# A change to a kernel

A Trainium2 kernel in raw Bass. Each change is traced through the code before it is run; then its result is given, and at the end why.

## The inputs

From the reference program:

~~~python
kernel_name = 'mk_perceiver_d2_seqx_r8_da69f1'
~~~

The reference program's inputs, by name, type and shape:

~~~text
x: float32 [2, 128, 128]
ctx_1024: float32 [2, 2048, 128]
mask_Bx1xSxS2_ff0: float32 [2, 1, 128, 2048]
L0_xattn_wq: float32 [128, 16, 8]
L0_xattn_wk: float32 [128, 16, 8]
L0_xattn_wv: float32 [128, 16, 8]
L0_xattn_wo: float32 [16, 8, 128]
L0_attn_W_dq: float32 [64, 128]
L0_attn_W_uq: float32 [128, 64]
L0_attn_W_dkv: float32 [64, 128]
L0_attn_W_uk: float32 [128, 64]
L0_attn_W_uv: float32 [128, 64]
L0_attn_W_o: float32 [128, 128]
L0_ffn_W: float32 [8, 128, 128]
L0_ffn_b: float32 [8, 128]
L0_ffn_logits: float32 [8]
L0_ffn_u: float32 [8]
L1_xattn_Wq: float32 [128, 128]
L1_xattn_Wk: float32 [128, 128]
L1_xattn_Wv: float32 [128, 128]
L1_xattn_Wo: float32 [128, 128]
L1_xattn_bo: float32 [128]
L1_attn_attn_w: float32 [384, 128]
L1_attn_attn_b: float32 [384]
L1_attn_out_w: float32 [128, 128]
L1_attn_out_b: float32 [128]
L1_ffn_router_weight: float32 [16, 128]
L1_ffn_e_bias: float32 [16]
L1_ffn_gate_w: float32 [16, 64, 128]
L1_ffn_up_w: float32 [16, 64, 128]
L1_ffn_down_w: float32 [16, 128, 64]
L1_ffn_sh_gate_w: float32 [128, 128]
L1_ffn_sh_up_w: float32 [128, 128]
L1_ffn_sh_down_w: float32 [128, 128]
~~~

## The kernel

This version passes the check below. Parts that the changes do not touch are left out, as marked.

~~~python
from contextlib import ExitStack
import numpy as np
import concourse.bass as bass
from concourse import mybir
F32 = mybir.dt.float32
BF16 = mybir.dt.bfloat16
U16 = mybir.dt.uint16
U32 = mybir.dt.uint32
I32 = mybir.dt.int32
ALU = mybir.AluOpType
ACT = mybir.ActivationFunctionType
AX = mybir.AxisListType
P = 128
B = 2
H = 16
HD = P // H
SK = 2048
NP = H // 2
NN = NP * B
KB = SK // P
PARTS = 3
# ... lines 22 to 26 left out
VP = 32
U = 4
E = 16
FB = E * 64 // P
FB1 = FB + 1
GROUPS = 4
SCALE = float(HD) ** -0.5
BIG = 3.0e38
BIGHALF = 2.0e38
EPS = 1e-5
ROUTED_SCALE = 2.5
# ... lines 38 to 53 stand in the diff
def perceiver_kernel(nc, packA, packB, packC, packR, packM, ffnW, ffnb, mask, ctxT, selq_d, rep_d, out):
    with ExitStack() as ctx:
        def sb(name, shape, dt=F32):
            return ctx.enter_context(nc.sbuf_tensor(name, shape, dt))
        sems = {}
        def S(name):
            if name not in sems:
                sems[name] = ctx.enter_context(nc.semaphore(name))
            return sems[name]
        bank = ctx.enter_context(nc.psum_tensor("bank", [P, 8, 512], F32))
        kscr = nc.dram_tensor("k_scratch", (2, B, PARTS, H, HD, SK), BF16, kind="Internal").ap()
        wA = sb("wA", [P, PK_A_W])
        wB = sb("wB", [P, PK_B_W])
        wC = sb("wC", [64, PK_C_W])
# ... lines 68 to 71 left out
        selq = sb("selq", [P, PARTS * NP * P], BF16)
        rep = sb("rep", [E, FB * P])
        ident_b = sb("ident_b", [P, P], BF16)
        two_ident = sb("two_ident", [P, 2, P])
# ... lines 76 to 78 left out
        kpair = [sb(f"kpair{i}", [P, SK], BF16) for i in range(U)]
        vpair = [sb(f"vpair{i}", [P, KB, VP]) for i in range(2)]
        q_f = sb("q_f", [P, B * P])
# ... lines 82 to 98 left out
        y0 = sb("y0", [P, B])
        yt = sb("yt", [P, B])
# ... lines 101 to 110 stand in the diff
        o_flat = sb("o_flat", [P, B, 512])
        s_mx = sb("s_mx", [P, 8, 4])
        s_rec = sb("s_rec", [P, B, H])
        att = sb("att", [P, B, P])
        attT = sb("attT", [P, B * P])
        w_g = sb("w_g", [P, P])
        w_gT = sb("w_gT", [P, P])
        k_effT = sb("k_effT", [64, P])
        v_eff = sb("v_eff", [64, P])
        wk_eff = sb("wk_eff", [P, P])
        wv_eff = sb("wv_eff", [P, P])
        gum = sb("gum", [1, 64])
# ... lines 123 to 125 left out
        flag_f = sb("flag_f", [P, 2])
        flag_i = sb("flag_i", [1, 1], I32)
        ones_col = sb("ones_col", [P, 1])
# ... lines 129 to 149 left out
        def B_(k, w=P):
            return wB[:, PK_B[k]:PK_B[k] + w]
        def C_(k):
            return wC[:, PK_C[k]:PK_C[k] + P]
        def R_(k, w=P):
            return wR[0:1, PK_R[k]:PK_R[k] + w]
        ident = A_("ident")
        ones_row = R_("ones")
        sel_o = B_("sel_o", 18).rearrange("p (a c) -> p a c", a=2)
        WK = [A_("wk0"), B_("wk1")]
        WV = [A_("wv0"), B_("wv1")]
        WQ = [A_("wq0"), B_("wq1")]
        WO = [A_("wo0"), B_("wo1")]
# ... lines 163 to 171 stand in the diff
            sp.dma_start(wA[:, :], packA).then_inc(S("in_A"), 16)
# ... lines 173 to 185 stand in the diff
                                     kparts[:, kp, b * SK:(b + 1) * SK]).then_inc(S(f"k_stored{b}"), 16)
            def load_k(l, p, b, u):
                for a in range(2):
                    row = a * HOFF
                    for kp in range(PARTS):
                        times = K_TIMES[kp]
                        src = kscr[l, b, kp, bass.ds(p * 2 + a, 1), :, :].rearrange("h d t -> (h d) t")
                        src = src.unsqueeze(0).to_broadcast([times, HD, SK])
                        sp.dma_start(kpair[u][row:row + times * HD, :], src).then_inc(S(f"k_loaded{u}"), 16)
                        row += times * HD
            def cross_k(l):
                for b in range(B):
                    sp.wait_ge(S(f"k_stored{b}"), 16 * PARTS * (l + 1))
                for n in range(3):
# ... lines 200 to 205 stand in the diff
                        load_k(l, i * 2 + (u + 3) // 2, (u + 3) % B, (u + 3) % U)
                sp.wait_ge(S("b_done"), 8 * (NN * l + 12))
                load_k(l, NP - 1, 1, 3)
            store_k(0)
            sp.wait_ge(S("k_ones"), U)
            cross_k(0)
            sp.dma_start(wM[:, :], packM).then_inc(S("in_M"), 16)
            sp.dma_start(rep[:, :], rep_d).then_inc(S("in_M"), 16)
            store_k(1)
            sp.wait_ge(S("idx"), 1)
            idx = sp.value_load(gidx[0:1, 0:1], min_val=0, max_val=7)
            sp.dma_start(wsel[:, :], ffnW[bass.ds(idx, 1), :, :]).then_inc(S("in_sel"), 16)
            sp.dma_start(bsel[:, :], ffnb[bass.ds(idx, 1), :]).then_inc(S("in_sel"), 16)
            cross_k(1)
            sp.wait_ge(S("y_ready"), 2)
            sp.dma_start(out.rearrange("b t d -> t b d"), x).then_inc(S("out_done"), 16)
            sp.wait_ge(S("out_done"), 16)
        @block.gpsimd
        def _(pool):
# ... lines 225 to 237 stand in the diff
            def prep_k(l, c):
                pool.wait_ge(S("k_mid"), 8 * l + c + 1)
                cols = slice(c * 512, (c + 1) * 512)
                pool.tensor_tensor(kparts[:, 2, cols], k_rest[c % 2][:, :], kparts[:, 1, cols], ALU.subtract) \
                    .then_inc(S("k_low"), 1)
            def cross_v(l):
                pool.wait_ge(S("v_copied"), 8 * (l + 1))
# ... lines 245 to 250 left out
                with pool.Fori(0, 4) as i:
                    for u in range(U):
                        W = KB * VW
                        src = vl[:, bass.ds(i * (U * W) + u * W, W)].rearrange("p (k w) -> p k w", w=VW)
                        one(i * U + u, src, u)
            def causal(l):
                for w in range(8):
                    pool.wait_ge(S("s_copied"), 8 * l + w + 1)
                    v = s_sb[:, w, :].rearrange("p (h k) -> p h k", h=4)
# ... lines 260 to 271 stand in the diff
            pool.wait_ge(S("v_pair"), NN)
# ... lines 273 to 285 stand in the diff
            norm("n5")
            for f in range(FB):
                pool.wait_ge(S("f_inner"), f + 1)
                pool.wait_ge(S("f_weight"), f // 2 + 1)
                pool.tensor_tensor(f_h[:, f, :], f_h[:, f, :], f_c[:, f, :], ALU.mult).then_inc(S("f_scaled"), 1)
        @block.scalar
        def _(act):
# ... lines 293 to 298 left out
            def copy(dst, src, scale=1.0):
                return act.activation(dst, src, ACT.Copy, scale=scale)
            def prep_k(l, c):
                k = 8 * l + c
                act.wait_ge(S("k_proj"), k + 1)
                if l and c % 4 == 0:
                    act.wait_ge(S(f"k_stored{c // 4}"), 16 * PARTS)
                copy(kparts[:, 0, c * 512:(c + 1) * 512], bank[:, k_bank(l, c), :]).then_inc(S("k_high"), 1)
            def prep_v(l, c):
                act.wait_ge(S("v_proj"), 8 * l + c + 1)
                b, kb = c // 4, (c % 4) * 4
                copy(v_all[l][:, :, b, kb:kb + 4, 0:16].rearrange("p a k w -> p k a w"),
                     bank[:, v_bank(l, c), :].rearrange("p (k a w) -> p k a w", k=4, a=NP)).then_inc(S("v_copied"), 1)
            def norm(ph):
                act.wait_ge(S(f"{ph}_xnTp"), 1)
                copy(xnT[:, :], bank[:, 0, 0:256]).then_inc(S(f"{ph}_xnT"), 1)
            def query(l):
                act.wait_ge(S("q_proj"), l + 1)
                copy(q_f[:, :], bank[:, 1, 0:256], SCALE).then_inc(S("q_f"), 1)
                act.wait_ge(S("q_f"), l + 1)
                copy(q_parts[:, 0, :], q_f[:, :]).then_inc(S("q_high"), 1)
            def cross(l):
# ... lines 321 to 330 left out
                def take_o(n, u):
                    act.wait_ge(S("pv_done"), n * 4 + (C_PV + 4 * g0))
                    copy(o_sb[(u + 1) % 2][:, :], bank[:, 7, 0:256]).then_inc(S("o_taken"), 1)
# ... lines 334 to 360 left out
                with act.Fori(0, 3) as i:
                    for v in range(1, U + 1):
                        body(i * U + v, v, True, True)
                for v in range(1, U):
                    n = 12 + v
                    body(n, v, n + 3 < NN, n + 1 < NN, n - 14 if n >= 14 else None)
# ... lines 367 to 375 stand in the diff
                copy(v32[:, :, :, 0:HD], bank[:, 3, 0:256].rearrange("p (b h d) -> p b h d", b=B, d=HD)) \
# ... lines 377 to 385 stand in the diff
                    copy(pT[:, w, :], bank[:, w % 2, :]).then_inc(S("p_copied1"), 1)
# ... lines 387 to 394 stand in the diff
                        p_copy(w - 5)
# ... lines 396 to 402 stand in the diff
            act.wait_ge(S("in_R"), 16)
            link(act.activation(gum[:, 0:8], R_("u", 8), ACT.Ln))
            act.activation(gum[:, 8:16], gum[:, 0:8], ACT.Ln, scale=-1.0).then_inc(S("gum_ln"), 1)
            act.wait_ge(S("gum_shift"), 1)
# ... lines 407 to 432 stand in the diff
            norm("n5")
            act.wait_ge(S("r_logits"), 1)
# ... lines 435 to 443 left out
            copy(combT[:, :], bank[0:E, 2, 0:256]).then_inc(S("combT"), 1)
# ... lines 445 to 451 left out
        def _(dve):
# ... lines 453 to 463 left out
            V.memset(ones_col[:, :], 1.0).then_inc(S("exp_done"), C_EXP)
            V.memset(r_gs[:, :, :], -BIG).then_inc(S("o_div"), C_DIV)
# ... lines 466 to 472 stand in the diff
                for b in range(B):
# ... lines 474 to 481 stand in the diff
                link(V.tensor_scalar(yt[:, :], yt[:, :], -0.5, 1.5, ALU.mult, ALU.add))
                link(V.tensor_tensor(rstd[:, :], yt[:, :], y0[:, :], ALU.mult))
# ... lines 484 to 489 stand in the diff
                dve.wait_ge(S("k_high"), k + 1)
                if k >= 2:
                    dve.wait_ge(S("k_low"), k - 1)
                V.tensor_tensor(k_rest[c % 2][:, :], bank[:, k_bank(l, c), :], kparts[:, 0, cols], ALU.subtract) \
                    .then_inc(S("k_rest1"), 1)
                dve.wait_ge(S("k_rest1"), k + 1)
                V.tensor_copy(kparts[:, 1, cols], k_rest[c % 2][:, :]).then_inc(S("k_mid"), 1)
            def query(l):
                dve.wait_ge(S("q_high"), l + 1)
                link(V.tensor_tensor(q_rest[:, :], q_f[:, :], q_parts[:, 0, :], ALU.subtract))
                link(V.tensor_copy(q_parts[:, 1, :], q_rest[:, :]))
                V.tensor_tensor(q_parts[:, 2, :], q_rest[:, :], q_parts[:, 1, :], ALU.subtract) \
                    .then_inc(S("q_split"), 1)
            def cross(l):
# ... lines 504 to 509 left out
                def rows(n, u):
# ... lines 511 to 519 left out
                def divide(n, off, b):
                    ps = bank[:, 6, 256:256 + 18].rearrange("p (a c) -> p a c", a=2)
                    dve.wait_ge(S("o_heads"), n + 16 * l)
                    V.reciprocal(o_rec[:, :], ps[:, :, HD]).then_inc(S("o_rec"), 1)
# ... lines 524 to 537 left out
                for n in range(3):
                    for w in range(4):
                        maxima(n, n, w)
                    if n < 2:
                        rows(n, n)
                with dve.Fori(0, 3) as i:
                    for v in range(1, U + 1):
                        body(i * U + v, v, i, True, True)
                for v in range(1, U):
                    n = 12 + v
# ... lines 548 to 555 stand in the diff
                link(last)
# ... lines 557 to 571 stand in the diff
                        .then_inc(S("s_max"), 1)
                def s_sub(w):
                    dve.wait_ge(S("s_max"), 8 * l + w + 1)
                    v = s_sb[:, w, :].rearrange("p (h k) -> p h k", h=4)
                    V.tensor_tensor(v, v, s_mx[:, w, :].unsqueeze(2).to_broadcast([P, 4, P]), ALU.subtract) \
                        .then_inc(S("s_sub"), 1)
                def p_copy(w):
                    dve.wait_ge(S("p_trans"), 8 * l + w + 1)
                    V.tensor_copy(pT[:, w, :], bank[:, w % 2, :]).then_inc(S("p_copied0"), 1)
# ... lines 581 to 589 stand in the diff
                    dve.wait_ge(S("o_back"), 2 * l + b + 1)
                    o = bank[:, 5 + b, :].rearrange("p (h w) -> p h w", w=VP)
                    link(V.reciprocal(s_rec[:, b, :], o[:, :, HD]))
                    V.tensor_tensor(att[:, b, :].rearrange("p (h d) -> p h d", h=H), o[:, :, 0:HD],
                                    s_rec[:, b, :].unsqueeze(2).to_broadcast([P, H, HD]), ALU.mult) \
                        .then_inc(S("att"), 1)
                dve.wait_ge(S("att"), 2 * l + 2)
                if l == 0:
                    link(V.tensor_tensor(x[:, :, :], att[:, :, :], x[:, :, :], ALU.add))
                else:
                    dve.wait_ge(S("att_out"), 1)
                    link(V.tensor_tensor(x[:, :, :], bank[:, 4, 0:256].rearrange("p (b d) -> p b d", b=B), x[:, :, :],
                                         ALU.add))
            dve.wait_ge(S("in_R"), 16)
# ... lines 604 to 646 stand in the diff
            self_attention(1)
            norm("n5")
            dve.wait_ge(S("r_exp"), 1)
            link(V.tensor_scalar(r_e[:, :, :], r_e[:, :, :], 1.0, None, ALU.add))
            link(V.reciprocal(r_sc[:, :, :], r_e[:, :, :]))
            link(V.tensor_tensor(r_scb[:, :, :], r_sc[:, :, :],
                                 bank[:, 1, 64:64 + E].unsqueeze(1).to_broadcast([P, B, E]), ALU.add))
            g4 = r_scb[:, :, :].rearrange("p b (g k) -> p (b g) k", k=4)
            V.tensor_tensor(r_six[:, :, 0:3], g4[:, :, 0:3], g4[:, :, 1:4], ALU.add)
            V.tensor_tensor(r_six[:, :, 3:5], g4[:, :, 0:2], g4[:, :, 2:4], ALU.add)
# ... lines 657 to 683 left out
            V.tensor_tensor(comb[:, :, :], r_mr2[:, :, :], r_sum[:, :].unsqueeze(2).to_broadcast([P, B, E]),
                            ALU.mult).then_inc(S("comb"), 1)
            for f in range(FB1 + 1):
                if f < FB1:
# ... lines 688 to 690 left out
                    V.scalar_tensor_tensor(f_a[:, f % 2, :], f_t[:, f, :], 1.0, bank[:, 3 + f % 4, 0:256],
                                           ALU.add, ALU.mult).then_inc(S("f_silu"), 1)
# ... lines 693 to 697 left out
            for b in range(B):
                dve.wait_ge(S("down_done"), 1)
                V.tensor_tensor(x[:, b, :], bank[:, b, 0:P], x[:, b, :], ALU.add).then_inc(S("y_ready"), 1)
        @block.tensor
        def _(pe):
            T = nc.tensor
            def mm(out_, lhsT, rhs, start=True, stop=True, **kw):
                return T.matmul(out_, lhsT=lhsT, rhs=rhs, start=start, stop=stop, **kw)
            def prep_k(l, c):
# ... lines 707 to 719 stand in the diff
                last.then_inc(S("v_proj"), 1)
            def norm(ph):
                for b in range(B):
                    pe.wait_ge(S(f"{ph}_xn"), b + 1)
                    last = T.transpose(bank[:, 0, b * P:(b + 1) * P], xn[:, b, :], ident)
                last.then_inc(S(f"{ph}_xnTp"), 1)
                pe.wait_ge(S(f"{ph}_xnT"), 1)
            def query(l):
                mm(bank[:, 1, 0:256], WQ[l], xnT[:, :]).then_inc(S("q_proj"), 1)
            def cross(l, masked):
                g0 = NN * l
                def put(p_off, b, done, extra=None):
# ... lines 732 to 737 left out
                    last.then_inc(S(done), 1)
# ... lines 739 to 743 left out
                def a_unit(n, u, w):
                    if w == 0:
                        pe.wait_ge(S("qm_put"), n + (g0 + 1))
                        pe.wait_ge(S(f"k_loaded{u % U}"), (n - u % U) * 24 + 96 * (g0 // U + 1))
# ... lines 748 to 825 left out
                for k in range(4):
# ... lines 827 to 835 left out
                    if k < 3:
                        m, w = ahead[2 * k + 1]
                        a_unit(m, m, w)
                pe.wait_ge(S("qm_put"), g0 + 4)
                put_exp(1, p_of(0, 1), 1)
                with pe.Fori(0, 3) as i:
                    for v in range(1, U + 1):
                        body(i * U + v, v, i, True, True, True)
                for v in range(1, U):
                    n = 12 + v
# ... lines 846 to 848 left out
            def cross_out(l):
                pe.wait_ge(S("o_div"), 16 * (l + 1) + C_DIV)
                pe.wait_ge(S("max_done"), 4 * NN * (l + 1))
                if l == 0:
                    pe.wait_ge(S("k_rest1"), 8 + 3)
                for b in range(B):
# ... lines 855 to 888 stand in the diff
                        pe.wait_ge(S(f"p_copied{w % 2}"), 4 * l + w // 2)
                    for h in range(4):
                        last = T.transpose(bank[:, w % 2, h * P:(h + 1) * P], s_sb[:, w, h * P:(h + 1) * P], ident)
                    last.then_inc(S("p_trans"), 1)
                def values(w):
# ... lines 894 to 900 stand in the diff
                    pe.wait_ge(S("o_flat"), 2 * l + b + 1)
                    for g in range(4):
# ... lines 903 to 914 stand in the diff
                        transposes(w - 4)
                        if w >= 5:
# ... lines 917 to 920 left out
                if l:
                    pe.wait_ge(S("att"), 4)
                    for b in range(B):
                        last = T.transpose(bank[:, 3, b * P:(b + 1) * P], att[:, b, :], ident)
                    last.then_inc(S("attT_p"), 1)
                    pe.wait_ge(S("attT"), 1)
                    for b in range(B):
                        mm(bank[:, 4, b * P:(b + 1) * P], attT[:, b * P:(b + 1) * P], B_("aoT"), stop=False)
                        last = mm(bank[:, 4, b * P:(b + 1) * P], ones_row, R_("bout"), start=False)
                    last.then_inc(S("att_out"), 1)
            pe.wait_ge(S("in_A"), 16)
# ... lines 932 to 955 stand in the diff
            pe.wait_ge(S("m_zero"), 2)
            pe.wait_ge(S("v_copied"), 8)
            pe.wait_ge(S("idents"), 1)
            entries = pe.value_load(flag_i[0:1, 0:1], min_val=0, max_val=P * B * SK)
            with pe.If(entries > 0):
                cross(0, True)
# ... lines 962 to 984 stand in the diff
            cross_out(1)
            norm("n4")
            self_attention(1)
            norm("n5")
            for b in range(B):
                mm(bank[:, 1, b * E:(b + 1) * E], xnT[:, b * P:(b + 1) * P], B_("router", E))
            mm(bank[:, 1, 64:64 + E], ones_row, R_("ebias", E)).then_inc(S("r_logits"), 1)
# ... lines 992 to 1032 left out
def constants():
    one = np.uint16(0x3F80)
    selq = np.zeros((P, PARTS, NP, P), np.uint16)
    for h in range(H):
        for s, (_, qp) in enumerate(SLOTS):
            for d in range(HD):
                selq[h * HD + d, qp, h // 2, (h % 2) * HOFF + s * HD + d] = one
    sel_o = np.zeros((P, 2, 9), np.float32)
    for t in range(4):
        for a in range(2):
            for d in range(HD):
# ... lines 1044 to 1060 stand in the diff
                            f["L0_xattn_wv"].reshape(P, P), f["L0_xattn_wo"].reshape(P, P), ident], axis=1)
    aw = f["L1_attn_attn_w"].reshape(H, 3, HD, P)
    ab = f["L1_attn_attn_b"].reshape(H, 3, HD)
    aq, ak, av = (aw[:, i].reshape(P, P).T for i in range(3))
# ... lines 1065 to 1071 stand in the diff
                            f["L1_ffn_e_bias"], np.ones(P, np.float32)])[None, :]
    down = np.concatenate([f["L1_ffn_down_w"].transpose(0, 2, 1).reshape(E * 64, P), f["L1_ffn_sh_down_w"].T], axis=0)
    packM = np.concatenate([f["L1_ffn_gate_w"].reshape(E * 64, P).T, f["L1_ffn_sh_gate_w"].T,
                            f["L1_ffn_up_w"].reshape(E * 64, P).T, f["L1_ffn_sh_up_w"].T,
                            down.reshape(FB1, P, P).transpose(1, 0, 2).reshape(P, FB1 * P)], axis=1)
    ctxT = f["ctx_1024"].reshape(B * SK, P).T
    ins = dict(packA=packA, packB=packB, packC=packC, packR=packR, packM=packM, ffnW=f["L0_ffn_W"], ffnb=f["L0_ffn_b"],
               mask=f["mask_Bx1xSxS2_ff0"], ctxT=ctxT, selq_d=selq, rep_d=rep)
# ... lines 1080 to 1089 left out
~~~

## The check

Each version is built for the chip and then run in the instruction-level simulator with its race detector on. The run must end, and the outputs must be finite and agree with the reference within bounds. A version can fail by a data race, a semaphore race, a deadlock, NaN or inf, wrong values, a read of memory that it has not written, or a refusal by the build. The simulator fills memory that was never written with NaN and refuses most reads of bytes that still belong to an earlier tile. The race detector takes semaphore waits and drains, with what follows from them, as order. Queue order serves between TensorE's matmuls and transposes, except in the row-tile case below; on another engine it does not order a compute instruction's write after an earlier compute instruction's read, whatever the distance. It also counts as data races, when nothing orders them, two engines on one PSUM bank and 32-partition quadrant, reads included; two matmuls from different row tiles of one tiling mode into one bank and quadrant; and two Pool instructions in which different Q7 cores both read or both write the same 16 partitions, the cores being counted from each operand's start partition. A wait on an engine's compute instruction covers its earlier compute instructions. Most reads of SBUF or PSUM bytes last written under another tensor's name are refused, padding included.

## Change 1, to the kernel above

~~~diff
--- before.py
+++ after.py
@@ -38,16 +38,16 @@
 PK_A = dict(x=0, wq0=256, wk0=384, wv0=512, wo0=640, ident=768)
 PK_A_W = 896
 PK_B = dict(wk1=0, wv1=128, wq1=256, wo1=384, w_oT=512, w_uv=640, w_uk=704, aq=768, ak=896, av=1024,
-            aoT=1152, router=1280, hsel=1296, sel_o=1300, bq=1318, bk=1319)
-PK_B_W = 1320
+            aoT=1152, router=1280, hsel=1296, qsel=1300, sel_o=1304, bq=1322, bk=1323)
+PK_B_W = 1324
 PK_C = dict(w_dq=0, w_uqT=128, w_dkv=256)
 PK_C_W = 384
 PK_R = dict(u=0, logits=8, bo1=16, bv=144, bout=272, ebias=400, ones=416)
 PK_R_W = 544
 PK_M = dict(gate=0, up=1152, down=2304)
 PK_M_W = 3456
-K1_BANK = (0, 1, 2, 3, 4, 5, 4, 3)
-K1_UNIT = 2
+K1_BANK = (0, 1, 2, 3, 2, 3, 2, 3)
+SUB_POOL = (1, 3, 5)
 C_EXP = 4
 C_PV = 16
 C_DIV = 2
@@ -101,10 +101,9 @@
         rstd = sb("rstd", [P, B])
         xn = sb("xn", [P, B, P])
         xnT = sb("xnT", [P, B * P])
-        qT = sb("qT", [P, B * P])
-        kT = sb("kT", [P, B * P])
         dead_v = v_all[0][:, :, :, :, :].rearrange("p a b k w -> p (a b k w)")
         kexp = dead_v[:, 0:B * 4 * P].rearrange("p (b j k) -> p b j k", b=B, j=4)
+        qexp = dead_v[:, B * 4 * P + B * H * VP:2 * B * 4 * P + B * H * VP].rearrange("p (b g q) -> p b g q", b=B, g=4)
         v32 = dead_v[:, B * 4 * P:B * 4 * P + B * H * VP].rearrange("p (b h w) -> p b h w", b=B, h=H)
         s_sb = sb("s_sb", [P, 2 * 4, 512])
         pT = mask_s[:, :, :].rearrange("p b (w n) -> p (b w) n", n=512)
@@ -163,9 +162,9 @@
         def r_bank(k):
             return 2 if k % 2 else 7
         def k_bank(l, c):
-            return K1_BANK[c] if l else 6 + c % 2
+            return K1_BANK[c] if l else 4 + c % 4
         def v_bank(l, c):
-            return 7 if l else 4 + c % 2
+            return 7 - c % 2 if l else 2 + c % 2
         block = ctx.enter_context(nc.Block())
         @block.sync
         def _(sp):
@@ -173,13 +172,12 @@
             for c in range(4):
                 sp.dma_start(ctxT_s[:, c * 1024:(c + 1) * 1024], ctxT[:, c * 1024:(c + 1) * 1024]) \
                     .then_inc(S(f"in_ctx{c}"), 16)
-            sp.dma_start(selq[:, :].bitcast(U16), selq_d).then_inc(S("in_selq"), 16)
-            sp.dma_start(wB[:, :], packB).then_inc(S("in_B"), 16)
-            sp.dma_start(wC[:, :], packC).then_inc(S("in_C"), 16)
             for b in range(B):
                 sp.dma_start(mask_s[:, b, :], mask[b, 0, :, :]).then_inc(S("in_mask"), 16)
             def store_k(l):
                 for b in range(B):
+                    if l == 0 and b:
+                        sp.dma_start(selq[:, :].bitcast(U16), selq_d).then_inc(S("in_selq"), 16)
                     sp.wait_ge(S("k_low"), 8 * l + 4 * b + 4)
                     for kp in range(PARTS):
                         sp.dma_start(kscr[l, b, kp, :, :, :],
@@ -200,6 +198,9 @@
                     if l:
                         sp.wait_ge(S("b_done"), 8 * (NN * l + n - 3))
                     load_k(l, n // B, n % B, n)
+                    if l == 0 and n == 1:
+                        sp.dma_start(wB[:, :], packB).then_inc(S("in_B"), 16)
+                        sp.dma_start(wC[:, :], packC).then_inc(S("in_C"), 16)
                 with sp.Fori(0, 3) as i:
                     for u in range(U):
                         sp.wait_ge(S("b_done"), i * 32 + (8 * (NN * l + u) + 1))
@@ -225,13 +226,8 @@
             pool.memset(mhalf[:, :], -0.5).then_inc(S("mhalf"), 1)
             for i in range(2):
                 pool.memset(vpair[i][:, :, :], 0.0).then_inc(S("v_zero"), 1)
-            for i in range(U):
+            for i in range(U // 2):
                 pool.memset(kpair[i][:, :], 1.0).then_inc(S("k_ones"), 1)
-            pool.wait_ge(S("in_A"), 16)
-            pool.tensor_copy(ident_b[:, :], ident)
-            for a in range(2):
-                last = pool.tensor_copy(two_ident[:, a, :], ident)
-            last.then_inc(S("idents"), 1)
             def norm(ph):
                 pool.wait_ge(S(f"{ph}_var"), 1)
                 pool.tensor_tensor(y0[:, :], ve[:, :], mhalf[:, :], ALU.pow).then_inc(S(f"{ph}_y0"), 1)
@@ -260,12 +256,20 @@
                     pool.affine_select(out=v, in_=v, compare_op=ALU.is_ge, fill=(-BIG if l == 0 else -10000.0),
                                        base=0, pattern=[[0, 4], [-1, P]], channel_multiplier=1) \
                         .then_inc(S("s_masked"), 1)
-                    if l == 0 and w == K1_UNIT:
-                        prep_k(1, 7)
+                    if w - 1 in SUB_POOL:
+                        pool.wait_ge(S("s_max"), 8 * l + w)
+                        v = s_sb[:, w - 1, :].rearrange("p (h k) -> p h k", h=4)
+                        pool.tensor_tensor(v, v, s_mx[:, w - 1, :].unsqueeze(2).to_broadcast([P, 4, P]),
+                                           ALU.subtract).then_inc(S("s_sub_pool"), 1)
             pool.wait_ge(S("mhalf"), 1)
             norm("n0")
             for c in range(8):
                 prep_k(0, c)
+            pool.wait_ge(S("in_A"), 16)
+            pool.tensor_copy(ident_b[:, :], ident)
+            for a in range(2):
+                last = pool.tensor_copy(two_ident[:, a, :], ident)
+            last.then_inc(S("idents"), 1)
             cross_v(0)
             for c in range(4):
                 prep_k(1, c)
@@ -273,13 +277,14 @@
             pool.memset(v32, 0.0).then_inc(S("v32_zero"), 1)
             pool.wait_ge(S("v32_zero"), 1)
             pool.memset(v32[:, :, :, HD:HD + 1], 1.0).then_inc(S("v32_ones"), 1)
+            norm("n1")
+            causal(0)
+            norm("n2")
             for c in range(4, 6):
                 prep_k(1, c)
-            norm("n1")
-            prep_k(1, 6)
-            causal(0)
-            norm("n2")
             norm("n3")
+            for c in range(6, 8):
+                prep_k(1, c)
             cross_v(1)
             norm("n4")
             causal(1)
@@ -367,9 +372,6 @@
                 take_o(NN, 0)
                 act.wait_ge(S("oT_p"), l + 1)
                 copy(oT[:, :], bank[:, 0, 0:256]).then_inc(S("oT"), 1)
-                if l == 0:
-                    for c in range(4, 7):
-                        prep_k(1, c)
             def self_attention(l):
                 act.wait_ge(S("v_self"), l + 1)
                 act.wait_ge(S("v32_ones"), 1)
@@ -377,9 +379,13 @@
                     .then_inc(S("v32"), 1)
                 def s_copy(w):
                     act.wait_ge(S("s_done"), 8 * l + w + 1)
-                    copy(s_sb[:, w, :], bank[:, 4 + w % 4, :]).then_inc(S("s_copied"), 1)
+                    copy(s_sb[:, w, :], bank[:, 4 + w % 3, :]).then_inc(S("s_copied"), 1)
                 def s_exp(w):
-                    act.wait_ge(S("s_sub"), 8 * l + w + 1)
+                    done = sum(k in SUB_POOL for k in range(w + 1))
+                    if w in SUB_POOL:
+                        act.wait_ge(S("s_sub_pool"), len(SUB_POOL) * l + done)
+                    else:
+                        act.wait_ge(S("s_sub"), (8 - len(SUB_POOL)) * l + w + 1 - done)
                     act.activation(s_sb[:, w, :], s_sb[:, w, :], ACT.Exp).then_inc(S("s_exp"), 1)
                 def p_copy(w):
                     act.wait_ge(S("p_trans"), 8 * l + w + 1)
@@ -387,8 +393,6 @@
                 for w in range(8 + 6):
                     if w < 8:
                         s_copy(w)
-                    if l == 0 and w == K1_UNIT:
-                        prep_k(1, 7)
                     if 3 <= w < 11:
                         s_exp(w - 3)
                     if w >= 6 and w % 2 == 0:
@@ -396,7 +400,7 @@
                     if w in (10, 13):
                         b = w // 13
                         act.wait_ge(S("pv_self"), 8 * l + 4 * b + 4)
-                        copy(o_flat[:, b, :], bank[:, 2 + 2 * b, :]).then_inc(S("o_flat"), 1)
+                        copy(o_flat[:, b, :], bank[:, 2 + b, :]).then_inc(S("o_flat"), 1)
                 if l:
                     act.wait_ge(S("attT_p"), 1)
                     copy(attT[:, :], bank[:, 3, 0:256]).then_inc(S("attT"), 1)
@@ -407,26 +411,33 @@
             act.activation(gum[:, 24:32], gum[:, 16:24], ACT.Exp).then_inc(S("gum_exp"), 1)
             act.wait_ge(S("gum_sum"), 1)
             act.activation(gum[:, 33:34], gum[:, 32:33], ACT.Ln).then_inc(S("gum_lse"), 1)
-            for c in range(2):
+            prep_k(0, 0)
+            norm("n0")
+            for c in range(1, 4):
                 prep_k(0, c)
-            norm("n0")
             query(0)
-            for c in range(2, 8):
+            for c in range(4, 8):
                 prep_k(0, c)
             for c in range(8):
                 prep_v(0, c)
             cross(0)
+            for c in range(2):
+                prep_v(1, c)
             norm("n1")
             self_attention(0)
-            for c in range(3):
+            for c in range(4, 6):
+                prep_k(1, c)
+            for c in range(2, 4):
                 prep_v(1, c)
             norm("n2")
-            for c in range(3, 6):
+            for c in range(6, 8):
+                prep_k(1, c)
+            for c in range(4, 6):
                 prep_v(1, c)
             norm("n3")
+            query(1)
             for c in range(6, 8):
                 prep_v(1, c)
-            query(1)
             cross(1)
             norm("n4")
             self_attention(1)
@@ -466,7 +477,18 @@
             V.memset(r_top[:, :, :], BIG)
             V.memset(r_top4[:, :, :], BIG).then_inc(S("pv_done"), C_PV)
             dve.wait_ge(S("pv_done"), C_PV)
-            def norm(ph, between=()):
+            def fold(step):
+                dve.wait_ge(S(f"fold{step}"), 1)
+                if step == 1:
+                    V.tensor_copy(w_g[:, :], bank[:, 4, 0:P])
+                    V.tensor_copy(w_gT[:, :], bank[:, 4, P:2 * P])
+                    V.tensor_copy(v_eff[:, :], bank[0:64, 4, 2 * P:3 * P]).then_inc(S("fold1_c"), 1)
+                elif step == 2:
+                    V.tensor_copy(wv_eff[:, :], bank[:, 5, 0:P])
+                    V.tensor_copy(k_effT[:, :], bank[0:64, 5, P:2 * P]).then_inc(S("fold2_c"), 1)
+                else:
+                    V.tensor_copy(wk_eff[:, :], bank[:, 4, 0:P]).then_inc(S("fold3_c"), 1)
+            def norm(ph, before=None, after=None):
                 for b in range(B):
                     last = V.bn_stats(st[:, b, :], x[:, b, :])
                 link(last)
@@ -474,8 +496,8 @@
                     last = V.bn_aggr(mv[:, b, :], st[:, b, :])
                 link(last)
                 V.tensor_scalar(ve[:, :], mv[:, :, 1], EPS, None, ALU.add).then_inc(S(f"{ph}_var"), 1)
-                for c in between:
-                    prep_k(1, c)
+                if before:
+                    before()
                 dve.wait_ge(S(f"{ph}_y0"), 1)
                 link(V.tensor_tensor(yt[:, :], y0[:, :], y0[:, :], ALU.mult))
                 link(V.tensor_tensor(yt[:, :], yt[:, :], ve[:, :], ALU.mult))
@@ -484,6 +506,8 @@
                 for b in range(B):
                     V.tensor_scalar(xn[:, b, :], x[:, b, :], mv[:, b, 0:1], rstd[:, b:b + 1],
                                     ALU.subtract, ALU.mult).then_inc(S(f"{ph}_xn"), 1)
+                if after:
+                    after()
             def prep_k(l, c):
                 k = 8 * l + c
                 cols = slice(c * 512, (c + 1) * 512)
@@ -548,8 +572,7 @@
                     body(n, v, 3, n + 2 < NN, n + 1 < NN, n - 14 if n >= 14 else None)
                 divide(NN, 16 * (NP - 1), 1)
                 if l == 0:
-                    for c in range(4, 6):
-                        prep_k(1, c)
+                    fold(1)
                 for b in range(B):
                     dve.wait_ge(S("o_out"), 2 * l + b + 1)
                     last = V.tensor_tensor(x[:, b, :], bank[:, 1 + b, 0:P], x[:, b, :], ALU.add)
@@ -557,15 +580,16 @@
             def self_attention(l):
                 bk, bq = (B_("bk", 1), B_("bq", 1)) if l else (0.0, 0.0)
                 for b in range(B):
+                    dve.wait_ge(S("q_self"), l + 1)
+                    q = bank[:, 1, b * P:(b + 1) * P].unsqueeze(1).to_broadcast([P, 4, P])
+                    V.scalar_tensor_tensor(qexp[:, b, :, :], q, bq,
+                                           B_("qsel", 4).unsqueeze(2).to_broadcast([P, 4, P]), ALU.add, ALU.mult) \
+                        .then_inc(S("qexp"), 1)
                     dve.wait_ge(S("k_self"), l + 1)
-                    V.scalar_tensor_tensor(kexp[:, b, :, :],
-                                           bank[:, 2, b * P:(b + 1) * P].unsqueeze(1).to_broadcast([P, 4, P]), bk,
+                    k = bank[:, 2, b * P:(b + 1) * P].unsqueeze(1).to_broadcast([P, 4, P])
+                    V.scalar_tensor_tensor(kexp[:, b, :, :], k, bk,
                                            B_("hsel", 4).unsqueeze(2).to_broadcast([P, 4, P]), ALU.add, ALU.mult) \
                         .then_inc(S("kexp"), 1)
-                    if b == 0:
-                        dve.wait_ge(S("q_self"), l + 1)
-                        V.tensor_scalar(qT[:, :], bank[:, 1, 0:256], bq, SCALE, ALU.add, ALU.mult) \
-                            .then_inc(S("qT"), 1)
                 def s_max(w):
                     dve.wait_ge(S("s_masked"), 8 * l + w + 1)
                     V.tensor_reduce(s_mx[:, w, :], s_sb[:, w, :].rearrange("p (h k) -> p h k", h=4), AX.X, ALU.max) \
@@ -581,9 +605,8 @@
                 for w in range(8 + 4):
                     if w < 8:
                         s_max(w)
-                        s_sub(w)
-                    if l == 0 and w == K1_UNIT:
-                        prep_k(1, 7)
+                        if w not in SUB_POOL:
+                            s_sub(w)
                     if w >= 4 and w % 2 == 0:
                         p_copy(w - 4)
                 for b in range(B):
@@ -604,43 +627,37 @@
             link(V.tensor_reduce(gum[:, 34:35], R_("logits", 8), AX.X, ALU.max))
             V.tensor_scalar(gum[:, 16:24], R_("logits", 8), gum[:, 34:35], None, ALU.subtract) \
                 .then_inc(S("gum_shift"), 1)
-            dve.wait_ge(S("gum_exp"), 1)
-            V.tensor_reduce(gum[:, 32:33], gum[:, 24:32], AX.X, ALU.add).then_inc(S("gum_sum"), 1)
+            for i in range(U // 2, U):
+                V.memset(kpair[i][:, :], 1.0).then_inc(S("k_ones"), 1)
+            def gum_sum():
+                dve.wait_ge(S("gum_exp"), 1)
+                V.tensor_reduce(gum[:, 32:33], gum[:, 24:32], AX.X, ALU.add).then_inc(S("gum_sum"), 1)
+            dve.wait_ge(S("in_A"), 16)
+            norm("n0", gum_sum)
             dve.wait_ge(S("gum_lse"), 1)
             link(V.tensor_scalar(gum[:, 36:44], gum[:, 16:24], gum[:, 33:34], None, ALU.subtract))
             dve.wait_ge(S("gum_ln"), 1)
             link(V.tensor_tensor(gum[:, 44:52], gum[:, 36:44], gum[:, 8:16], ALU.subtract))
             link(V.max(gum[:, 52:60], gum[:, 44:52]))
             V.max_index(gidx[:, :], gum[:, 52:60], gum[:, 44:52]).then_inc(S("idx"), 1)
-            dve.wait_ge(S("in_A"), 16)
-            norm("n0")
-            for c in range(2):
+            for c in range(4):
                 prep_k(0, c)
             query(0)
-            for c in range(2, 8):
+            for c in range(4, 8):
                 prep_k(0, c)
             dve.wait_ge(S("in_mask"), 32)
             mflat = mask_s[:, :, :].rearrange("p b t -> p (b t)")
             V.tensor_scalar(v_scratch(s_sb), mflat, 0.0, None, ALU.not_equal, ALU.add, accum_out=flag_f[:, 0:1]) \
                 .then_inc(S("flag_rows"), 1)
-            dve.wait_ge(S("fold1"), 1)
-            V.tensor_copy(w_g[:, :], bank[:, 2, 0:P])
-            V.tensor_copy(w_gT[:, :], bank[:, 2, P:2 * P])
-            V.tensor_copy(v_eff[:, :], bank[0:64, 2, 2 * P:3 * P]).then_inc(S("fold1_c"), 1)
-            dve.wait_ge(S("fold2"), 1)
-            V.tensor_copy(wv_eff[:, :], bank[:, 3, 0:P])
-            V.tensor_copy(k_effT[:, :], bank[0:64, 3, P:2 * P]).then_inc(S("fold2_c"), 1)
-            dve.wait_ge(S("fold3"), 1)
-            V.tensor_copy(wk_eff[:, :], bank[:, 2, 0:P]).then_inc(S("fold3_c"), 1)
             dve.wait_ge(S("flag_sum"), 1)
-            V.tensor_copy(flag_i[:, :], bank[0:1, 3, 0:1]).then_inc(S("flag"), 1)
+            V.tensor_copy(flag_i[:, :], bank[0:1, 1, 0:1]).then_inc(S("flag"), 1)
             cross(0)
-            norm("n1", (6,))
+            norm("n1", lambda: fold(2), lambda: fold(3))
             self_attention(0)
-            norm("n2")
+            norm("n2", lambda: prep_k(1, 4), lambda: prep_k(1, 5))
             dve.wait_ge(S("ff_out"), 1)
             link(V.tensor_tensor(x[:, :, :], bank[:, 1, 0:256].rearrange("p (b d) -> p b d", b=B), x[:, :, :], ALU.add))
-            norm("n3")
+            norm("n3", lambda: prep_k(1, 6), lambda: prep_k(1, 7))
             query(1)
             cross(1)
             norm("n4")
@@ -707,13 +724,14 @@
                 k = 8 * l + c
                 if l == 0:
                     pe.wait_ge(S(f"in_ctx{c // 2}"), 16)
-                if c >= 2:
-                    pe.wait_ge(S("k_rest1"), k - 1)
+                free = k - 1 if l else k - 3
+                if free > 0 and c >= (2 if l else 4):
+                    pe.wait_ge(S("k_rest1"), free)
                 mm(bank[:, k_bank(l, c), :], WK[l], ctxT_s[:, c * 512:(c + 1) * 512]).then_inc(S("k_proj"), 1)
             def prep_v(l, c):
                 k = 8 * l + c
-                if l or c >= 2:
-                    pe.wait_ge(S("v_copied"), k if l else k - 1)
+                if c >= 2:
+                    pe.wait_ge(S("v_copied"), k - 1)
                 for i in range(4):
                     last = mm(bank[:, v_bank(l, c), i * P:(i + 1) * P],
                               ctxT_s[:, c * 512 + i * P:c * 512 + (i + 1) * P], WV[l])
@@ -855,34 +873,42 @@
                     last = T.transpose(bank[:, 0, b * P:(b + 1) * P], onorm[:, b, :], ident)
                 last.then_inc(S("oT_p"), 1)
                 if l == 0:
-                    for c in range(4, 6):
-                        prep_k(1, c)
+                    pe.wait_ge(S("in_B"), 16)
+                    pe.wait_ge(S("in_C"), 16)
+                    mm(bank[:, 4, 0:P], C_("w_dq"), C_("w_uqT"))
+                    mm(bank[:, 4, P:2 * P], C_("w_uqT"), C_("w_dq"))
+                    mm(bank[0:64, 4, 2 * P:3 * P], B_("w_uv", 64), B_("w_oT")).then_inc(S("fold1"), 1)
                 pe.wait_ge(S("oT"), l + 1)
                 for b in range(B):
                     last = mm(bank[:, 1 + b, 0:P], oT[:, b * P:(b + 1) * P], WO[l], stop=(l == 0))
                     if l:
                         last = mm(bank[:, 1 + b, 0:P], ones_row, R_("bo1"), start=False)
                     last.then_inc(S("o_out"), 1)
+                if l == 0:
+                    pe.wait_ge(S("fold1_c"), 1)
+                    mm(bank[:, 5, 0:P], C_("w_dkv"), v_eff[:, :])
+                    mm(bank[0:64, 5, P:2 * P], B_("w_uk", 64), w_gT[:, :]).then_inc(S("fold2"), 1)
             def self_attention(l):
                 wq, wk, wv = (B_("aq"), B_("ak"), B_("av")) if l else (w_g[:, :], wk_eff[:, :], wv_eff[:, :])
-                mm(bank[:, 2, 0:256], wk, xnT[:, :]).then_inc(S("k_self"), 1)
                 mm(bank[:, 1, 0:256], wq, xnT[:, :]).then_inc(S("q_self"), 1)
                 if l == 0:
-                    pe.wait_ge(S("k_rest1"), 8 + 7)
+                    pe.wait_ge(S("fold3_c"), 1)
+                mm(bank[:, 2, 0:256], wk, xnT[:, :]).then_inc(S("k_self"), 1)
+                if l == 0:
+                    pe.wait_ge(S("k_rest1"), 8 + 4)
                 for b in range(B):
                     last = mm(bank[:, 3, b * P:(b + 1) * P], xnT[:, b * P:(b + 1) * P], wv, stop=(l == 0))
                     if l:
                         last = mm(bank[:, 3, b * P:(b + 1) * P], ones_row, R_("bv"), start=False)
                 last.then_inc(S("v_self"), 1)
-                pe.wait_ge(S("qT"), l + 1)
                 def scores(w):
                     b, g = w // 4, w % 4
-                    rows = slice(g * 32, (g + 1) * 32)
+                    pe.wait_ge(S("qexp"), 2 * l + b + 1)
                     pe.wait_ge(S("kexp"), 2 * l + b + 1)
-                    if w >= 4:
-                        pe.wait_ge(S("s_copied"), 8 * l + w - 3)
-                    mm(bank[:, 4 + g, :], qT[rows, b * P:(b + 1) * P],
-                       kexp[rows, b, :, :].rearrange("p j k -> p (j k)")).then_inc(S("s_done"), 1)
+                    if w >= 3:
+                        pe.wait_ge(S("s_copied"), 8 * l + w - 2)
+                    mm(bank[:, 4 + w % 3, :], qexp[:, b, g, :],
+                       kexp[:, b, :, :].rearrange("p j k -> p (j k)")).then_inc(S("s_done"), 1)
                 def transposes(w):
                     pe.wait_ge(S("s_exp"), 8 * l + w + 1)
                     if w >= 2:
@@ -894,7 +920,7 @@
                     b, g = w // 4, w % 4
                     pe.wait_ge(S(f"p_copied{w % 2}"), 4 * l + w // 2 + 1)
                     for t in range(4):
-                        last = mm(bank[t * 32:(t + 1) * 32, 2 + 2 * b, g * P:(g + 1) * P], v32[:, b, 4 * g + t, :],
+                        last = mm(bank[t * 32:(t + 1) * 32, 2 + b, g * P:(g + 1) * P], v32[:, b, 4 * g + t, :],
                                   pT[:, w, t * P:(t + 1) * P])
                     last.then_inc(S("pv_self"), 1)
                 def back(b):
@@ -903,12 +929,8 @@
                         last = T.transpose(bank[:, 5 + b, g * P:(g + 1) * P], o_flat[:, b, g * P:(g + 1) * P], ident)
                     last.then_inc(S("o_back"), 1)
                 for w in range(8 + 4):
-                    if w < 2:
-                        for g in range(4):
-                            scores(4 * w + g)
-                    if l == 0 and w == 0:
-                        pe.wait_ge(S("v32"), 1)
-                        prep_k(1, 7)
+                    if w < 8:
+                        scores(w)
                     if w >= 4:
                         if w == 4:
                             pe.wait_ge(S("v32"), l + 1)
@@ -932,24 +954,16 @@
             for c in range(2):
                 prep_k(0, c)
             norm("n0")
+            for c in range(2, 4):
+                prep_k(0, c)
             query(0)
-            for c in range(2, 8):
+            for c in range(4, 8):
                 prep_k(0, c)
             for c in range(8):
                 prep_v(0, c)
-            pe.wait_ge(S("in_B"), 16)
-            pe.wait_ge(S("in_C"), 16)
-            mm(bank[:, 2, 0:P], C_("w_dq"), C_("w_uqT"))
-            mm(bank[:, 2, P:2 * P], C_("w_uqT"), C_("w_dq"))
-            mm(bank[0:64, 2, 2 * P:3 * P], B_("w_uv", 64), B_("w_oT")).then_inc(S("fold1"), 1)
-            pe.wait_ge(S("fold1_c"), 1)
-            mm(bank[:, 3, 0:P], C_("w_dkv"), v_eff[:, :])
-            mm(bank[0:64, 3, P:2 * P], B_("w_uk", 64), w_gT[:, :]).then_inc(S("fold2"), 1)
-            pe.wait_ge(S("fold2_c"), 1)
-            mm(bank[:, 2, 0:P], C_("w_dkv"), k_effT[:, :]).then_inc(S("fold3"), 1)
-            pe.wait_ge(S("fold3_c"), 1)
+            pe.wait_ge(S("q_f"), 1)
             pe.wait_ge(S("flag_rows"), 1)
-            mm(bank[0:1, 3, 0:1], flag_f[:, 0:1], ones_col[:, :]).then_inc(S("flag_sum"), 1)
+            mm(bank[0:1, 1, 0:1], flag_f[:, 0:1], ones_col[:, :]).then_inc(S("flag_sum"), 1)
             pe.wait_ge(S("flag"), 1)
             pe.wait_ge(S("q_split"), 1)
             pe.wait_ge(S("in_selq"), 16)
@@ -962,23 +976,31 @@
             with pe.Else():
                 cross(0, False)
             cross_out(0)
-            prep_k(1, 6)
+            for c in range(2):
+                prep_v(1, c)
+            pe.wait_ge(S("fold2_c"), 1)
+            mm(bank[:, 4, 0:P], C_("w_dkv"), k_effT[:, :]).then_inc(S("fold3"), 1)
             norm("n1")
             self_attention(0)
-            for c in range(3):
-                prep_v(1, c)
+            for c in range(4, 6):
+                prep_k(1, c)
+            prep_v(1, 2)
+            pe.wait_ge(S("att"), 2)
+            prep_v(1, 3)
             norm("n2")
             pe.wait_ge(S("in_sel"), 32)
             for b in range(B):
                 mm(bank[:, 1, b * P:(b + 1) * P], xnT[:, b * P:(b + 1) * P], wsel[:, :], stop=False)
                 last = mm(bank[:, 1, b * P:(b + 1) * P], ones_row, bsel[:, :], start=False)
             last.then_inc(S("ff_out"), 1)
-            for c in range(3, 6):
+            for c in range(6, 8):
+                prep_k(1, c)
+            for c in range(4, 6):
                 prep_v(1, c)
             norm("n3")
+            query(1)
             for c in range(6, 8):
                 prep_v(1, c)
-            query(1)
             pe.wait_ge(S("q_split"), 2)
             pe.wait_ge(S("v_copied"), 16)
             cross(1, False)
@@ -1044,17 +1066,19 @@
                 sel_o[t * 32 + a * HD + d, a, d] = 1.0
             sel_o[t * 32 + 2 * HD, a, HD] = 1.0
     hsel = np.zeros((P, 4), np.float32)
+    qsel = np.zeros((P, 4), np.float32)
     for h in range(H):
         hsel[h * HD:(h + 1) * HD, h % 4] = 1.0
+        qsel[h * HD:(h + 1) * HD, h // 4] = SCALE
     rep = np.zeros((E, FB * P), np.float32)
     for e in range(E):
         rep[e, e * 64:(e + 1) * 64] = 1.0
-    return selq.reshape(P, PARTS * NP * P), sel_o.reshape(P, 18), hsel, rep
+    return selq.reshape(P, PARTS * NP * P), sel_o.reshape(P, 18), hsel, qsel, rep
 def kernel(**inp):
     import concourse.bacc as bacc
     from concourse.bass_utils import run_bass_kernel_spmd
     f = {k: np.ascontiguousarray(v) for k, v in inp.items()}
-    selq, sel_o, hsel, rep = constants()
+    selq, sel_o, hsel, qsel, rep = constants()
     x = f["x"]
     ident = np.eye(P, dtype=np.float32)
     packA = np.concatenate([x[0], x[1], f["L0_xattn_wq"].reshape(P, P), f["L0_xattn_wk"].reshape(P, P),
@@ -1065,7 +1089,7 @@
     bq, bk, bv = (ab[:, i].reshape(P) for i in range(3))
     packB = np.concatenate([f["L1_xattn_Wk"].T, f["L1_xattn_Wv"].T, f["L1_xattn_Wq"].T, f["L1_xattn_Wo"].T,
                             f["L0_attn_W_o"].T, f["L0_attn_W_uv"], f["L0_attn_W_uk"], aq, ak, av,
-                            f["L1_attn_out_w"].T, f["L1_ffn_router_weight"].T, hsel, sel_o,
+                            f["L1_attn_out_w"].T, f["L1_ffn_router_weight"].T, hsel, qsel, sel_o,
                             bq[:, None], bk[:, None]], axis=1)
     packC = np.concatenate([f["L0_attn_W_dq"], f["L0_attn_W_uq"].T, f["L0_attn_W_dkv"]], axis=1)
     packR = np.concatenate([f["L0_ffn_u"], f["L0_ffn_logits"], f["L1_xattn_bo"], bv, f["L1_attn_out_b"],
~~~

### Trace

1. The hunks in order:
   - Constants: packB gains `qsel`. K1_BANK becomes (0,1,2,3,2,3,2,3). SUB_POOL=(1,3,5) is new and K1_UNIT goes.
   - Buffers: `qT` and `kT` go; `qexp` is a slice of v_all[0].
   - Banks: k_bank(0,c)=4+c%4, v_bank is 2+c%2 or 7-c%2.
   - Sync: selq moves into `store_k(0)`; wB and wC move into `cross_k(0)`.
   - Pool: two kpair memsets remain, idents move later, three score subtractions are added, and prep_k(1,4..7) moves.
   - ACT: score banks become 4+w%3, exp waits split, o_flat reads bank 2+b, preps are reordered.
   - DVE: `fold` is a function, norms take callbacks, qexp is added, two kpair memsets are added, and s_sub is split.
   - PE: prep waits change, folds move to banks 4 and 5, scores use all 128 rows, values use bank 2+b, and prep_k(1,4..7) moves.
   - Host: qsel is built and packed.

2. Packing: hsel at 1296 has 4 columns, qsel 1300, sel_o 1304 (18 columns), bq 1322, bk 1323, total 1324. The concatenation has the same order. For head h, qsel selects group h//4 and hsel selects h%4, so their product keeps only head 4g+j, scaled once. Scores therefore keep their meaning.

3. Does `qexp` overlap v32? kexp occupies elements 0..1023, v32 1024..2047 (2·16·32), and qexp 2048..3071. They are disjoint. Each element of qexp used by PE is written by the two DVE instructions, and `scores` waits for `qexp` at 2l+b+1. The operands are one PSUM and one SBUF tensor, legal on DVE.

4. Layer 0 K banks: c=4 reuses bank 4 and waits k_rest1 ≥ 1; c=7 waits 4. Each is the subtraction of chunk c-4, which itself follows ACT's copy through `k_high`. Layer 1: c=4 in bank 2 waits 11 (chunk 2), c=5 in bank 3 waits 12 (chunk 3), c=6 waits 13, c=7 waits 14. All reuses close. V matmuls with c>=2 wait k-1, which is the copy of c-2.

5. Startup: can `gum_sum` within norm n0 block? DVE has already incremented gum_shift; ACT computes Exp and waits gum_sum; DVE supplies it before waiting n0_y0. ACT then needs k_proj 1, which PE issues before its norm. PE chunks 2 and 3 need no wait, so query(0) is reached. No cycle. The flag matmul in bank 1 waits q_f, so ACT's query read is over.

6. k_ones: Pool gives 2 and DVE gives 2, and sync waits 4, which only all four satisfy. `idents` on Pool follows eight prep_k(0), none of which needs PE's cross. It closes.

7. Subtraction counts: for w=1,3,5 ACT waits s_sub_pool 1,2,3; for w=0,2,4,6,7 it waits s_sub 1,2,3,4,5. Layer 1 adds 3 and 5. Pool at w=2 waits s_max 2, which DVE computes after s_masked 2, already issued by Pool. At w=6 it waits s_max 6, after s_masked 6. No cycle there, and s_mx is complete before Pool reads it.

8. Self-attention banks: score w=3 reuses bank 4 and waits s_copied 1; w=7 in bank 5 waits 5, the copy of w=4. values(0) writes bank 2 at loop w=5, after scores(4) waited kexp 2, so DVE's reads of k_self are finished. values(4) writes bank 3 after the v32 wait. transposes(1) writes bank 1 after qexp 2. Back into banks 5 and 6 follows o_flat, which ACT issues after all s_copies. These close.

9. Folds: fold1 in bank 4 is read by DVE after divide; PE needs fold1_c only after issuing o_out. fold2 uses bank 5; fold3 in bank 4 follows fold2_c, which lies behind the fold1 copies on DVE. DVE runs fold(2) before waiting n1_y0, and PE issues fold3 before norm n1. PE waits fold3_c before k_self. No cycle.

10. wB: `pe.wait_ge(S("in_B"), 16)` used to stand before cross(0) and now stands in cross_out(0). `sel_o` is in wB, and DVE's divide reads the 18-column `o_heads` result in bank 6 during cross(0). The instruction producing it is in left-out PE lines, so whether it has its own in_B wait is not printed. The Trainium skill's page "DMA: Bandwidth & Descriptors" states that completion is not FIFO per issuing engine, so a k_loaded wait would not cover wB. A race is possible here and depends on hidden lines.

11. selq: sync issues it before waiting k_low 8, and PE waits in_selq 16. Closed.

12. Layer 1 K store: does moving prep_k(1,6) and (1,7) behind the feed-forward affect sync? Sync's order is `cross_k(0)`, packM, rep, `store_k(1)`, `sp.wait_ge(S("idx"), 1)`, then the two DMAs incrementing in_sel. In store_k(1), `sp.wait_ge(S("k_low"), 8 * l + 4 * b + 4)` is 12 for b=0 and 16 for b=1. Thus wsel and bsel are not issued until k_low is 16.

13. Count k_low. Pool contributes 8 in layer 0, four for c=0..3, and two for c=4,5 after norm n2: 14. The last two are `for c in range(6, 8): prep_k(1, c)` on Pool after norm n3. They wait k_mid 15 and 16, produced by DVE in norm n3's callbacks, which wait k_high 15 and 16 from ACT, which waits k_proj 15 and 16 from PE.

14. PE after norm n2 executes `pe.wait_ge(S("in_sel"), 32)`, then the wsel matmuls incrementing ff_out, and only afterwards `for c in range(6, 8): prep_k(1, c)`. k_proj therefore remains 14. PE waits in_sel, sync waits k_low 16, and k_low 16 needs the matmuls behind PE's wait. DVE also stops at ff_out before norm n3.

15. Could anything else supply in_sel? Its only increments in the printed sync stream stand after store_k(1). Before the change prep_k(1,6) ran before norm n1 and prep_k(1,7) inside self_attention(0), so k_low reached 16 ahead of PE's in_sel wait. The change turns that order into a cycle on every schedule.

16. Remaining: prep_k(1,4) on DVE inside norm n2 waits k_high 13 and k_low 11; both are available since PE issues it before n2. The cycle is confined to chunks 6 and 7.

17. Ranking: the sync/PE cycle is certain from printed lines. The wB race would come earlier in time but rests on an unseen instruction and wait. The forecast is a hang with in_sel at 0, k_low at 14 and PE waiting for 32.

Verdict before the run: it deadlocks (chance of passing: 2 in 100).

### Result

The version failed with a data race.

~~~text
RaceCondition: Single-core race (core 0)
READ(wB) without proper synchronization with prior op WRITE(wB) that updates in_B to 16, but this READ only waited on in_B >= 0. The prior op is SDMA packets on HWDGE queue of SP (qSPDynamicHW) engines 0,1,2,3,4,5,6,7,8,9,10,11,12,13,14,15 (#26 on engine 0).
Prior Instruction I-83 :  SP DMACopy out=[dt.float32@wB_set:[[1324, 128], [1, 1324]]] in=[dt.float32@in_packB_set:[[1324, 128], [1, 1324]]] queue=qSPDynamicHW mode=Copy oob_is_err=True cce_op=AluOpType.bypass single_packet=False ant_dge_precooked=True  update:S[in_B]+=16
Current Instruction I-4031 :  PE Matmult wait:S[o_div]>=R[PE_tmp_3894] out=[dt.float32@bank_set+3328:[[4096, 128], [1, 9]]] in=[dt.float32@wB_set+1304:[[1324, 128], [1, 9]], dt.float32@o_sb0_set:[[256, 128], [1, 128]]] start_tensor_calc=True stop_tensor_calc=True tile_size=(128, 128) tile_position=(0, 0) 
~~~

## Trying a fix

Step 10 found this: I-4031, the PE matmul reading `sel_o` at wB+1304, waits on o_div only, while I-83 raises in_B to 16. PE needs in_B before `cross(0)`. The same patch breaks the in_sel cycle of steps 12 to 15 by issuing the wsel and bsel loads before `store_k(1)`.

~~~diff
--- before.py
+++ after.py
@@ -213,9 +213,9 @@
             sp.dma_start(wM[:, :], packM).then_inc(S("in_M"), 16)
             sp.dma_start(rep[:, :], rep_d).then_inc(S("in_M"), 16)
-            store_k(1)
             sp.wait_ge(S("idx"), 1)
             idx = sp.value_load(gidx[0:1, 0:1], min_val=0, max_val=7)
             sp.dma_start(wsel[:, :], ffnW[bass.ds(idx, 1), :, :]).then_inc(S("in_sel"), 16)
             sp.dma_start(bsel[:, :], ffnb[bass.ds(idx, 1), :]).then_inc(S("in_sel"), 16)
+            store_k(1)
             cross_k(1)
             sp.wait_ge(S("y_ready"), 2)
@@ -968,4 +968,5 @@
             pe.wait_ge(S("q_split"), 1)
             pe.wait_ge(S("in_selq"), 16)
+            pe.wait_ge(S("in_B"), 16)
             pe.wait_ge(S("m_zero"), 2)
             pe.wait_ge(S("v_copied"), 8)
~~~

Sync issues the wB load without needing PE's cross, so the new wait adds no cycle and orders both branches of the If. DVE raises idx before its first prep_k, so in_sel reaches 32 with k_low still at 14, and chunks 6 and 7 can follow. No count or space changes. The remaining risk is a race in the left-out lines, such as another user of bytes in the reordered banks, hidden until now. Chance of passing: 77 in 100.

The patched version passed the check.

The run confirms that the two hunks together pass the check; the patched version was not run on a chip. The in_B wait cures the race. No run tested either hunk alone, so that the first hunk was also needed rests on reading the printed code. PE's opening units of `cross(0)` now also wait for packB, an overlap given up; a wait just before the first `sel_o` matmul would keep it. The in_B wait in `cross_out(0)` is now redundant.

## Why change 1 failed

The deciding rule comes from the skill page on DMA: only the full count of 16 means that a DMA's data has landed, and completion is not FIFO per issuing engine, so here a `k_loaded` wait, on DMAs that run on fewer SDMA engines than wB's 16, does not stand in for in_B, and a wait on another engine's progress does so only if that engine already knew wB loaded, by its own wait or through an engine it had waited for. Before the change, PE's in_B wait stood ahead of `cross(0)` and protected this read. A chip could also feed stale `wB` bytes to the matmul, since nothing orders the two; how often was not measured.

The trace in hindsight. Step 10 found the moved wait, and step 17 set it below the cycle. Step 17 says the race "would come earlier in time but rests on an unseen instruction and wait", and so named a later hang as the first failure. Step 5 is also wrong that PE chunks 2 and 3 need no wait: both wait for `in_ctx1`. Sync issues that load without waiting for PE, so the step's finding of no cycle stands.

The printed code gave strong evidence. `sel_o` is two blocks of nine columns, and `divide` reads exactly such an 18-column block after `o_heads`. The change itself adds an in_B wait in `cross_out(0)`, which would be redundant if `cross(0)`, which runs first, had one of its own. The diff adds none in `cross`. DVE needs `o_heads` throughout `cross(0)`, long before PE's in_sel wait after `norm("n2")`, so the race is met first.

Steps 12 to 15 recount correctly: k_low stops at 14, `store_k(1)` needs 16, in_sel stays 0. That hang was never run; the patched version lacks it, as `store_k(1)` now follows both in_sel DMAs.

To carry over. When a wait on a packed weight DMA is moved later, list every slice of that buffer and check each reader that runs before the wait's new place. Rank the faults by where in the program they are met, even when a later one is more certain.
